# A change to a kernel

A Trainium2 kernel in Tile for eight cores. Each change is traced through the code before it is run; then its result is given, and at the end why.

## The inputs

From the reference program:

~~~python
kernel_name = 'mk_recurrent_d1_jaxref_r8_7c90e2'
~~~

The reference program's inputs, by name, type and shape, before any split over the cores:

~~~text
L0_attn_x: bfloat16 [4, 1024, 256]
L0_attn_q_w: bfloat16 [256, 256]
L0_attn_q_b: bfloat16 [256]
L0_attn_k_w: bfloat16 [256, 256]
L0_attn_k_b: bfloat16 [256]
L0_attn_v_w: bfloat16 [256, 256]
L0_attn_v_b: bfloat16 [256]
L0_attn_o_w: bfloat16 [256, 256]
L0_attn_o_b: bfloat16 [256]
L0_ffn_gate_w: bfloat16 [256, 8]
L0_ffn_fc1_w: bfloat16 [8, 256, 256]
L0_ffn_fc1_b: bfloat16 [8, 256]
L0_ffn_fc2_w: bfloat16 [8, 256, 256]
L0_ffn_fc2_b: bfloat16 [8, 256]
L0_ffn_alpha: bfloat16 [8]
~~~

## The kernel

This version passes the check below. Parts that the changes do not touch are left out, as marked.

~~~python
from contextlib import ExitStack
import concourse.bass as bass
from concourse import mybir
F32 = mybir.dt.float32
BF16 = mybir.dt.bfloat16
U32 = mybir.dt.uint32
ACTF = mybir.ActivationFunctionType
ALU = mybir.AluOpType
ENG = mybir.EngineType
AX = mybir.AxisListType
SHIFT = 25.0
HI = 75.0
LO = 68.0
EPS = 1e-5
def input_shard_spec():
    return {"L0_attn_x": (("core_a", "core_b"), None, None)}
def kernel(tc, ins, outs):
    nc = tc.nc
    out = outs[0]
    x = ins["L0_attn_x"]
    with ExitStack() as st:
        st.enter_context(nc.allow_low_precision(reason="bf16 operands, fp32 accumulation"))
        st.enter_context(nc.allow_non_contiguous_dma(reason="small bias loads"))
        sb = st.enter_context(tc.sbuf_pool(name="sb", bufs=1))
        wk = st.enter_context(tc.sbuf_pool(name="wk", bufs=2))
# ... lines 26 to 28 left out
        sm = st.enter_context(tc.psum_pool(name="sm", bufs=1))
        dram = st.enter_context(tc.tile_pool(name="dr", bufs=1, space=bass.MemoryType.DRAM))
# ... lines 31 to 33 left out
        xa = sb.tile([128, 8, 256], BF16, name="xa")
        wnat = {n: sb.tile([128, 2, 256], BF16, name=f"w{n}n") for n in "qkvo"}
        qraw = sb.tile([1, 4, 4, 16], BF16, name="qraw")
        kraw = sb.tile([1, 4, 4, 16], BF16, name="kraw")
        vcol = sb.tile([128, 2], BF16, name="vcol")
        obraw = sb.tile([1, 256], BF16, name="obraw")
        qA = sb.tile([128, 4, 4, 32], BF16, name="qA")
        kA = sb.tile([128, 4, 4, 32], BF16, name="kA")
        qR = sb.tile([128, 128], BF16, name="qR")
        kR = sb.tile([128, 128], BF16, name="kR")
        gwt = sb.tile([128, 2, 8], BF16, name="gwt")
        f1 = sb.tile([128, 8, 2, 256], BF16, name="f1")
        f2 = sb.tile([128, 8, 2, 256], BF16, name="f2")
        fb1 = sb.tile([128, 8, 2], BF16, name="fb1")
        alp = sb.tile([128, 8], BF16, name="alp")
        def load_x(eng, t):
            js = slice(2 * t, 2 * t + 2)
            eng.dma_start(out=xa[:, js, :], in_=xr[:, js, :])
        def load_w(eng, n):
            eng.dma_start(
                out=wnat[n][:],
                in_=ins[f"L0_attn_{n}_w"][:, :].rearrange("(c p) d -> p c d", p=128),
            )
        def load_f(eng, t_, n, e):
            eng.dma_start(
                out=t_[:, e : e + 4],
                in_=ins[f"L0_ffn_{n}_w"][e : e + 4].rearrange("e (c p) i -> p e c i", p=128),
            )
        epst = sb.tile([128, 1], F32, name="epst")
        nc.vector.memset(epst[:], EPS)
        dum = sb.tile([128, 1], F32, name="dum")
        nc.scalar.activation(out=dum[:], in_=epst[:], func=ACTF.Sqrt, bias=epst[:])
        load_x(nc.sync, 0)
        load_w(nc.sync, "q")
# ... lines 68 to 80 left out
        )
        def iota(ap, pat, base=0, cm=0):
            nc.gpsimd.iota(ap, pat, base=base, channel_multiplier=cm,
                           allow_small_or_imprecise_dtypes=True)
        pidx = sb.tile([128, 1], F32, name="pidx")
        idc = sb.tile([128, 128], F32, name="idc")
        jlo = sb.tile([128, 128], F32, name="jlo")
        irow = sb.tile([33, 128], F32, name="irow")
        thr = sb.tile([128, 1], F32, name="thr")
        par = sb.tile([128, 8], F32, name="par")
        mhalf = sb.tile([128, 4], F32, name="mhalf")
        hsrc = sb.tile([128, 2], F32, name="hsrc")
        wqT = sb.tile([128, 2, 16, 32], BF16, name="wqT")
        wkT = sb.tile([128, 2, 16, 32], BF16, name="wkT")
        VA = sb.tile([128, 8, 16, 32], BF16, name="VA")
        ones = sb.tile([128, 128], BF16, name="ones")
        cmb = sb.tile([128, 4, 32], BF16, name="cmb")
        cT = sb.tile([128, 4, 128], BF16, name="cT")
        fb2 = sb.tile([128, 256], BF16, name="fb2")
        obr = sb.tile([128, 256], BF16, name="obr")
        ident = sb.tile([128, 128], BF16, name="ident")
        hv = sb.tile([128, 1], F32, name="hv")
        perm = sb.tile([128, 128], BF16, name="perm")
        mA = sb.tile([128, 2, 128], BF16, name="mA")
        mB = sb.tile([128, 2, 64], BF16, name="mB")
        iota(pidx[:], [[0, 1]], cm=1)
        iota(idc[:], [[1, 128]])
        iota(jlo[:, 0:64], [[2, 64]])
        iota(jlo[:, 64:128], [[2, 64]], base=1)
        nc.gpsimd.memset(wqT[:], 0.0)
        nc.vector.memset(hsrc[:, 0:1], 0.0)
        nc.vector.memset(hsrc[:, 1:2], 1.0)
        nc.vector.memset(mhalf[:], -0.5)
        warmt = sb.tile([128, 512], BF16, name="warmt")
        nc.vector.memset(warmt[:], 0.0)
        nc.vector.memset(qA[:], 0.0)
        nc.vector.memset(kA[:], 0.0)
        nc.vector.memset(qR[:], 0.0)
        nc.vector.memset(kR[:], 0.0)
# ... lines 120 to 126 left out
        nc.vector.memset(kA[32:33, :, :, 0:1], -1.0)
        nc.vector.tensor_scalar(out=ident[:], in0=idc[:], scalar1=pidx[:], scalar2=None,
                                op0=ALU.is_equal)
        iota(irow[:], [[2, 128]])
        nc.gpsimd.memset(wkT[:], 0.0)
        nc.gpsimd.memset(VA[:, :, :, 0:1], 1.0)
        nc.gpsimd.memset(VA[:, :, :, 17:32], 0.0)
        for g in range(4):
            iota(thr[32 * g : 32 * g + 32, :], [[0, 1]], cm=4)
        iota(par[:], [[1, 8]])
        nc.gpsimd.memset(ones[:], 1.0)
        nc.gpsimd.memset(cmb[:], 0.0)
        nc.gpsimd.memset(cT[:], 0.0)
        nc.gpsimd.memset(fb2[:], 0.0)
        nc.gpsimd.memset(obr[:], 0.0)
        every = sb.tile([128, 4, 8, 256], BF16, name="every")
        cc = st.enter_context(
# ... lines 144 to 147 left out
        xo = sb.tile([128, 4, 256], BF16, name="xo")
# ... lines 149 to 162 left out
        def c_perm():
            nc.vector.tensor_copy(out=hv[:], in_=hsrc[:, bass.ds(h, 1)])
            nc.vector.tensor_scalar(out=jlo[:, 0:64], in0=jlo[:, 0:64], scalar1=hv[:],
                                    scalar2=None, op0=ALU.add)
            nc.vector.tensor_scalar(out=jlo[:, 64:128], in0=jlo[:, 64:128], scalar1=hv[:],
                                    scalar2=None, op0=ALU.subtract)
            nc.vector.tensor_scalar(out=perm[:], in0=jlo[:], scalar1=pidx[:], scalar2=None,
                                    op0=ALU.is_equal)
        def c_rows():
            nc.vector.tensor_copy(out=qR[32:33, :], in_=jlo[32:33, :])
            nc.vector.tensor_scalar(out=kR[32:33, :], in0=irow[32:33, :], scalar1=hv[32:33, :],
                                    scalar2=None, op0=ALU.add)
            nc.vector.tensor_copy(out=qA[0:1, :, :, 1:17], in_=qraw[:])
            nc.vector.tensor_scalar(out=kA[0:1, :, :, 1:17], in0=kraw[:], scalar1=0.25,
                                    scalar2=None, op0=ALU.mult)
        def mask_consts():
            for b in range(2):
                thb = sb.tile([128, 1], F32, name=f"thb{b}")
                nc.vector.tensor_scalar(out=thb[:], in0=thr[:], scalar1=2.0 * b, scalar2=hv[:],
                                        op0=ALU.add, op1=ALU.add)
                nc.vector.tensor_scalar(out=mB[:, b, :], in0=jlo[:, 0:64], scalar1=thb[:],
                                        scalar2=None, op0=ALU.is_equal)
                nc.vector.tensor_scalar(out=mA[:, b, :], in0=jlo[:], scalar1=thb[:],
                                        scalar2=-1.0e30, op0=ALU.is_gt, op1=ALU.mult)
        sel = sb.tile([128, 2, 4, 16], BF16, name="sel")
        inv = sb.tile([16, 4, 4, 2], F32, name="inv")
        lov = sb.tile([16, 4], F32, name="lov")
        mN = sb.tile([128, 2, 128], BF16, name="mN")
        mpad = sb.tile([128, 4, 4, 32], BF16, name="mpad")
        gm = sb.tile([16, 4, 4], F32, name="gm")
        mx0 = sb.tile([128, 2, 4, 4], F32, name="mx0")
        mx11 = sb.tile([128, 2, 4, 4], F32, name="mx11")
        gsqs = {}
        def guard_memsets():
            nc.gpsimd.memset(sel[:], 0.0)
            for g in range(4):
                for T in range(4):
                    c = 4 * T + g
                    nc.gpsimd.memset(sel[32 * g : 32 * g + 32, 0, T, c : c + 1], 1.0)
            nc.gpsimd.memset(inv[:], 0.0)
            for t in range(1, 4):
                for J in range(2 * t + 2):
                    if (t, J) != (1, 1):
                        lim = HI + SHIFT + max(0, 256 * t - 128 * J - 127)
                        nc.gpsimd.memset(inv[:, t, J // 2, J % 2 : J % 2 + 1], 1.0 / (lim * lim))
            nc.gpsimd.memset(lov[:, 0:1], 0.0)
            nc.gpsimd.memset(lov[:, 1:4], 1.0 / (LO - SHIFT))
            nc.gpsimd.memset(mpad[:], 0.0)
        def guard_consts():
            d1 = sb.tile([128, 2], F32, name="gd1")
            tok = sb.tile([128, 2], F32, name="tok")
            nc.vector.tensor_scalar(out=d1[:, 0:1], in0=thr[:], scalar1=4.0, scalar2=None,
                                    op0=ALU.is_ge)
            nc.vector.tensor_scalar(out=d1[:, 1:2], in0=thr[:], scalar1=64.0, scalar2=d1[:, 0:1],
                                    op0=ALU.is_le, op1=ALU.mult)
            nc.vector.tensor_scalar(out=sel[:, 0], in0=sel[:, 0], scalar1=d1[:, 1:2], scalar2=None,
                                    op0=ALU.mult)
            nc.vector.tensor_scalar(out=sel[:, 1], in0=sel[:, 0], scalar1=-1.0, scalar2=None,
                                    op0=ALU.mult)
            nc.vector.tensor_scalar(out=tok[:, 0:1], in0=pidx[:], scalar1=2.0, scalar2=hv[:],
                                    op0=ALU.mult, op1=ALU.add)
            nc.vector.tensor_scalar(out=tok[:, 1:2], in0=tok[:, 0:1], scalar1=-128.0, scalar2=None,
                                    op0=ALU.add)
            for b in range(2):
                nc.vector.tensor_scalar(out=mN[:, b, :], in0=jlo[:], scalar1=tok[:, b : b + 1],
                                        scalar2=-1.0e30, op0=ALU.is_gt, op1=ALU.mult)
        def guard_sq(t):
            gsq = gsqs[t] = wk.tile([128, 4, 512], BF16, name="gsq")
            js = slice(2 * t, 2 * t + 2)
            q = QT[:, :, js, :].rearrange("p t j c -> p t (j c)")
            e = nc.vector if t == 3 else nc.gpsimd
            e.tensor_tensor(out=gsq[:, :, 0:256], in0=q, in1=q, op=ALU.mult)
            e.tensor_tensor(out=gsq[:, :, 256:384], in0=KT[t][:], in1=KT[t][:], op=ALU.mult)
            for j in range(2):
                e.tensor_tensor(
                    out=gsq[:, :, 384 + 64 * j : 448 + 64 * j], in0=QT[:, :, 2 * t + j, 0:64],
                    in1=KT[t][:, :, 64 * j : 64 * j + 64], op=ALU.mult)
        def guard_pe(t):
            gp = sm.tile([16, 4, 128], F32, name="oacc", tag="oacc")
            for T in range(4):
                for s_, a, b in ((0, 0, 3), (1, 3, 4)):
                    nc.tensor.matmul(
                        out=gp[:, a:b, :], lhsT=sel[:, s_, T, :],
                        rhs=gsqs[t][:, T, 128 * a : 128 * b], start=T == 0 and s_ == 0,
                        stop=T == 3, skip_group_check=True)
            nc.vector.tensor_reduce(out=gm[:, t, :], in_=gp[:], axis=AX.X, op=ALU.max)
        def flag_out(name, terms):
            fp = sm.tile([1, 1], F32, name="oacc", tag="oacc")
            for i, (v, n) in enumerate(terms):
                nc.tensor.matmul(out=fp[:], lhsT=v[:], rhs=ones[0:n, 0:1], start=i == 0,
                                 stop=i == len(terms) - 1)
            f = sb.tile([1, 1], U32, name=name)
            nc.vector.tensor_scalar(out=f[:], in0=fp[:], scalar1=1.0, scalar2=None, op0=ALU.min)
            return f
        def guard_flag():
            cs = sb.tile([16, 36], F32, name="cs")
            c4 = cs[:, 0:32].rearrange("p (t c j) -> p t c j", t=4, c=4)
            bc = [16, 4, 4, 2]
            nc.vector.tensor_tensor(
                out=c4, in0=gm[:, :, 2:3].unsqueeze(3).to_broadcast(bc),
                in1=gm[:, :, 0:2].unsqueeze(1).to_broadcast(bc), op=ALU.mult)
            nc.vector.tensor_tensor(out=c4, in0=c4, in1=inv[:], op=ALU.mult)
            nc.vector.tensor_tensor(out=cs[:, 32:36], in0=gm[:, :, 3], in1=lov[:], op=ALU.mult)
            cm = sb.tile([16, 1], F32, name="cm")
            nc.vector.tensor_reduce(out=cm[:], in_=cs[:], axis=AX.X, op=ALU.max)
            v16 = sb.tile([16, 1], BF16, name="v16")
            nc.vector.tensor_scalar(out=v16[:], in0=cm[:], scalar1=1.0, scalar2=None,
                                    op0=ALU.is_gt)
            m11 = sb.tile([128, 1], F32, name="m11")
            nc.vector.tensor_reduce(out=m11[:], in_=mx11[:, 1], axis=AX.XY, op=ALU.max)
            v128 = sb.tile([128, 1], BF16, name="v128")
            nc.vector.tensor_scalar(out=v128[:], in0=m11[:], scalar1=HI + 128.0, scalar2=None,
                                    op0=ALU.is_gt)
            return flag_out("flgA", [(v128, 128), (v16, 16)])
        def max_half(t, J, gp, mx):
            s_ = big.tile([128, 2, 512], F32, name="big", tag="big")
            for T in range(4):
                for g2 in range(2):
                    g = 2 * gp + g2
                    nc.tensor.matmul(
                        out=s_[:, g2, 128 * T : 128 * T + 128],
                        lhsT=KT[t][32 * g : 32 * g + 32, T, :],
                        rhs=QT[32 * g : 32 * g + 32, T, J, :], start=T == 0,
                        stop=T == 3 and J < 2 * t, tile_position=(32 * g, 0),
                        skip_group_check=True)
            if J >= 2 * t:
                for g2 in range(2):
                    nc.tensor.matmul(
                        out=s_[:, g2, :].rearrange("p (t c) -> p t c", t=4), lhsT=ident[:],
                        rhs=mN[:, J - 2 * t, :].unsqueeze(1).to_broadcast([128, 4, 128]),
                        start=False, stop=True, skip_group_check=True)
            nc.vector.tensor_reduce(
                out=mx[:, J, 2 * gp : 2 * gp + 2, :],
                in_=s_[:].rearrange("p g (t c) -> p g t c", t=4), axis=AX.X, op=ALU.max)
        def max_apply(t, mx, kp):
            m = mx[:, 0]
            if t:
                nc.vector.tensor_scalar(out=m, in0=m, scalar1=-256.0 * t, scalar2=None, op0=ALU.add)
            for J in range(1, 2 * t + 2):
                nc.vector.scalar_tensor_tensor(out=m, in0=mx[:, J], scalar=128.0 * J - 256.0 * t,
                                               in1=m, op0=ALU.add, op1=ALU.max)
            nc.vector.tensor_scalar(out=mpad[:, :, :, 18].rearrange("p t g -> p g t"), in0=m,
                                    scalar1=-1.0, scalar2=None, op0=ALU.mult)
            for T in range(4):
                nc.tensor.matmul(out=kp[:, T, :], lhsT=mpad[:, T].rearrange("p g d -> p (g d)"),
                                 rhs=ident[:], start=True, stop=True)
            nc.vector.tensor_tensor(out=KT[t][:], in0=KT[t][:], in1=kp, op=ALU.add)
        def true_max(t):
            nb = 2 * t + 2
            mx = sb.tile([128, nb, 4, 4], F32, name=f"mx{t}")
            for g in range(4):
                for T in range(4):
                    for J in range(0, nb, 4):
                        n = min(4, nb - J)
                        s_ = sm.tile([128, n, 128], F32, name="oacc", tag="oacc")
                        nc.tensor.matmul(
                            out=s_[:], lhsT=KT[t][32 * g : 32 * g + 32, T, :],
                            rhs=QT[32 * g : 32 * g + 32, T, J : J + n, :], start=True, stop=True,
                            tile_position=(32 * g, 0))
                        if J + n == nb:
                            nc.vector.tensor_tensor(out=s_[:, n - 2 : n, :], in0=s_[:, n - 2 : n, :],
                                                    in1=mN[:], op=ALU.add)
                        nc.vector.tensor_reduce(out=mx[:, J : J + n, g, T], in_=s_[:], axis=AX.X,
                                                op=ALU.max)
            kp = sm.tile([128, 4, 128], F32, name="oacc", tag="oacc")
            max_apply(t, mx, kp[:])
        def if_flag(f):
            rv = nc.values_load(f[0:1, 0:1], engines=[ENG.PE, ENG.DVE], min_val=0, max_val=1)
            with tc.If(rv == 1):
                for t in (1, 2, 3):
                    true_max(t)
        CQ = sb.tile([128, 4, 128], F32, name="CQ")
        CK = sb.tile([128, 4, 128], F32, name="CK")
        def cq_ck():
            for A, r, C, tag in ((qA, qR, CQ, "mm"), (kA, kR, CK, "oacc")):
                cp = sm.tile([128, 4, 128], F32, name=tag, tag=tag)
                for T in range(4):
                    nc.tensor.matmul(out=cp[:, T, :], lhsT=A[:, T].rearrange("o g d -> o (g d)"),
                                     rhs=r[:], start=True, stop=True)
                nc.scalar.activation(out=C[:], in_=cp[:], func=ACTF.Copy)
        wvT = sb.tile([128, 2, 256], BF16, name="wvT")
        woT = sb.tile([128, 2, 256], BF16, name="woT")
        def wtrans(n):
            tag = "mm" if n in "qo" else "oacc"
            ps = sm.tile([128, 2, 256], BF16, name=tag, tag=tag)
            for oc in range(2):
                for kc in range(2):
                    nc.tensor.transpose(
                        out=ps[:, kc, oc * 128 : (oc + 1) * 128],
                        in_=wnat[n][:, oc, kc * 128 : (kc + 1) * 128],
                        identity=ident[:],
                    )
            return ps
        def wev(n, ps):
            if n in "qk":
                nc.scalar.activation(
                    out=(wqT if n == "q" else wkT)[:, :, :, 1:17],
                    in_=ps[:].rearrange("p c (h d) -> p c h d", d=16),
                    func=ACTF.Copy, scale=1.0 if n == "q" else 0.25,
                )
            else:
                nc.scalar.activation(out=(wvT if n == "v" else woT)[:], in_=ps[:], func=ACTF.Copy)
        def fold_bias():
            bp = sm.tile([1, 256], F32, name="mm", tag="mm")
            for kc in range(2):
                nc.tensor.matmul(out=bp[:], lhsT=vcol[:, kc : kc + 1], rhs=woT[:, kc, :],
                                 start=kc == 0, stop=kc == 1)
            nc.vector.tensor_tensor(out=obr[0:1, :], in0=bp[:], in1=obraw[:], op=ALU.add)
        xn = sb.tile([128, 8, 256], BF16, name="xn")
        xnT = sb.tile([128, 2, 8, 128], BF16, name="xnT")
        QT = sb.tile([128, 4, 8, 128], BF16, name="QT")
        KT = [sb.tile([128, 4, 128], BF16, name=f"KT{t}") for t in range(4)]
        lnb = {}
        def ln_stats(t):
            st6 = lnp.tile([128, 2, 6], F32, name="st6")
            mv = lnp.tile([128, 2, 2], F32, name="mv")
            rs = lnp.tile([128, 2], F32, name="rs")
            for i in range(2):
                nc.vector.bn_stats(out=st6[:, i, :], in_=xa[:, 2 * t + i, :])
            for i in range(2):
                nc.vector.bn_aggr(out=mv[:, i, :], in_=st6[:, i, :])
            nc.scalar.activation(out=rs[:], in_=mv[:, :, 1], func=ACTF.Sqrt, bias=epst[:])
            lnb[t] = (mv, rs)
        def ln_apply(t):
            mv, rs = lnb[t]
            nc.vector.reciprocal(out=rs[:], in_=rs[:])
            for i in range(2):
                nc.vector.tensor_scalar(
                    out=xn[:, 2 * t + i, :], in0=xa[:, 2 * t + i, :], scalar1=mv[:, i, 0:1],
                    scalar2=rs[:, i : i + 1], op0=ALU.subtract, op1=ALU.mult,
                )
        def trans(t):
            ps = big.tile([128, 2, 2, 128], F32, name="big", tag="big")
            for kc in range(2):
                for i in range(2):
                    nc.tensor.matmul(
                        out=ps[:, kc, i, :], lhsT=xn[:, 2 * t + i, kc * 128 : (kc + 1) * 128],
                        rhs=perm[:], start=True, stop=True,
                    )
            nc.scalar.activation(out=xnT[:, :, 2 * t : 2 * t + 2, :], in_=ps[:], func=ACTF.Copy)
        qps = {}
        kvs = {}
        def q_mm(t):
            qp = qps[t] = big.tile([128, 4, 256], F32, name="big", tag="big")
            for T in range(4):
                for kc in range(2):
                    nc.tensor.matmul(
                        out=qp[:, T, :], lhsT=wqT[:, kc, 4 * T : 4 * T + 4, :],
                        rhs=xnT[:, kc, 2 * t : 2 * t + 2, :], start=kc == 0, stop=kc == 1,
                    )
        def q_ev(t):
            nc.vector.tensor_tensor(
                out=QT[:, :, 2 * t : 2 * t + 2, :],
                in0=qps[t][:].rearrange("p t (j c) -> p t j c", j=2),
                in1=CQ[:].unsqueeze(2).to_broadcast([128, 4, 2, 128]), op=ALU.add)
        def kv_mm(t):
            kv = kvs[t] = big.tile([128, 2, 512], F32, name="big", tag="big")
            kp = kv[:, 0].rearrange("p (t c) -> p t c", t=4)
            for T in range(4):
                for kc in range(2):
                    nc.tensor.matmul(
                        out=kp[:, T, :], lhsT=wkT[:, kc, 4 * T : 4 * T + 4, :],
                        rhs=xnT[:, kc, 2 * t : 2 * t + 2, 0:64], start=kc == 0, stop=kc == 1,
                    )
            vp = kv[:, 1].rearrange("p (j c) -> p j c", j=2)
            for i in range(2):
                for kc in range(2):
                    nc.tensor.matmul(
                        out=vp[:, i, :], lhsT=xnT[:, kc, 2 * t + i, :], rhs=wvT[:, kc, :],
                        start=kc == 0, stop=kc == 1,
                    )
        def k_ev(t):
            nc.vector.tensor_tensor(
                out=KT[t][:], in0=kvs[t][:, 0].rearrange("p (t c) -> p t c", t=4),
                in1=CK[:], op=ALU.add)
        def v_ev(t):
            nc.scalar.activation(
                out=VA[:, 2 * t : 2 * t + 2, :, 1:17],
                in_=kvs[t][:, 1].rearrange("p (j h d) -> p j h d", j=2, d=16), func=ACTF.Copy)
        def warm(n):
            wp = big.tile([128, 2, 512], F32, name="big", tag="big")
            for i in range(n):
                nc.tensor.matmul(out=wp[:, 0, :], lhsT=warmt[:, 0:128], rhs=warmt[:],
                                 start=True, stop=True)
        xoT = sb.tile([128, 2, 512], BF16, name="xoT")
        G = sb.tile([128, 8, 512], BF16, name="G")
        fb1f = sb.tile([128, 8, 2], F32, name="fb1f")
        def router_pe():
            ps = big.tile([128, 2, 512], F32, name="big", tag="big")
            for kc in range(2):
                for J in range(8):
                    nc.tensor.matmul(
                        out=ps[:, kc, 64 * J : 64 * J + 64],
                        lhsT=xa[:, J, kc * 128 : (kc + 1) * 128], rhs=perm[:, 0:64],
                        start=True, stop=True)
            nc.scalar.activation(out=xoT[:], in_=ps[:], func=ACTF.Copy)
        def router_lg():
            lgp = sm.tile([128, 5, 8], F32, name="mm", tag="mm")
            for t in range(4):
                for kc in range(2):
                    nc.tensor.matmul(out=lgp[:, t, :], lhsT=xoT[:, kc, 128 * t : 128 * t + 128],
                                     rhs=gwt[:, kc, :], start=kc == 0, stop=kc == 1)
            for kc in range(2):
                nc.tensor.matmul(out=lgp[:, 4, :], lhsT=ones[:], rhs=gwt[:, kc, :],
                                 start=kc == 0, stop=kc == 1)
            return lgp
        def fb1c():
            nc.vector.tensor_copy(out=fb1f[:], in_=fb1[:])
        def router_stats():
            st2 = sb.tile([128, 4, 6], F32, name="st2")
            mv2 = sb.tile([128, 4, 2], F32, name="mv2")
            rs2 = sb.tile([128, 4], F32, name="rs2")
            for t in range(4):
                nc.vector.bn_stats(out=st2[:, t, :], in_=xo[:, t, :])
            for t in range(4):
                nc.vector.bn_aggr(out=mv2[:, t, :], in_=st2[:, t, :])
            nc.vector.tensor_scalar(out=rs2[:], in0=mv2[:, :, 1], scalar1=EPS, scalar2=None,
                                    op0=ALU.add)
            nc.gpsimd.tensor_tensor(out=rs2[:], in0=rs2[:], in1=mhalf[:], op=ALU.pow)
            return mv2, rs2
        def router_dve(lgp, rst):
            mv2, rs2 = rst
            gs = sb.tile([128, 8], F32, name="gs")
            nc.vector.tensor_copy(out=gs[:], in_=lgp[:, 4, :])
            lg = sb.tile([128, 4, 8], F32, name="lg")
            nmg = sb.tile([128, 4, 8], F32, name="nmg")
            bc = [128, 4, 8]
            nc.gpsimd.tensor_tensor(out=nmg[:], in0=gs[:].unsqueeze(1).to_broadcast(bc),
                                    in1=mv2[:, :, 0:1].to_broadcast(bc), op=ALU.mult)
            nc.vector.tensor_tensor(out=lg[:], in0=lgp[:, 0:4, :], in1=nmg[:], op=ALU.subtract)
            return lg, rs2, bc
        def router_dve1(r):
            lg, rs2, bc = r
            nc.vector.tensor_tensor(out=lg[:], in0=lg[:],
                                    in1=rs2[:].unsqueeze(2).to_broadcast(bc), op=ALU.mult)
            mx = sb.tile([128, 4, 8], F32, name="mx")
            mi = sb.tile([128, 4, 8], U32, name="mi")
            for t in range(4):
                nc.vector.max(out=mx[:, t, :], in_=lg[:, t, :])
            for t in range(4):
                nc.vector.max_index(out=mi[:, t, :], in_max=mx[:, t, :], in_values=lg[:, t, :])
            mif = sb.tile([128, 4, 2], F32, name="mif")
            nc.vector.tensor_copy(out=mif[:], in_=mi[:, :, 0:2])
            dl = sb.tile([128, 4], F32, name="dl")
            ex = sb.tile([128, 4], F32, name="ex")
            w12 = sb.tile([128, 4, 2], F32, name="w12")
            nc.gpsimd.tensor_tensor(out=dl[:], in0=mx[:, :, 1], in1=mx[:, :, 0], op=ALU.subtract)
            oh = sb.tile([128, 4, 2, 8], F32, name="oh")
            bc4 = [128, 4, 2, 8]
            nc.vector.tensor_tensor(
                out=oh[:], in0=par[:].unsqueeze(1).unsqueeze(1).to_broadcast(bc4),
                in1=mif[:].unsqueeze(3).to_broadcast(bc4), op=ALU.is_equal)
            return lg, oh, dl, ex, w12, bc, bc4
        def router_exp(r):
            nc.scalar.activation(out=r[3][:], in_=r[2][:], func=ACTF.Tanh, scale=0.5)
        def router_dve2(r):
            lg, oh, dl, ex, w12, bc, bc4 = r
            for k in range(2):
                nc.gpsimd.tensor_scalar(out=w12[:, :, k], in0=ex[:], scalar1=k - 0.5, scalar2=0.5,
                                        op0=ALU.mult, op1=ALU.add)
            nc.gpsimd.tensor_tensor(out=oh[:], in0=oh[:],
                                    in1=w12[:].unsqueeze(3).to_broadcast(bc4), op=ALU.mult)
            nc.gpsimd.tensor_tensor(out=lg[:], in0=oh[:, :, 0, :], in1=oh[:, :, 1, :], op=ALU.add)
            nc.gpsimd.tensor_tensor(out=cmb[:, :, 0:8], in0=lg[:],
                                    in1=alp[:].unsqueeze(1).to_broadcast(bc), op=ALU.mult)
        def router_out():
            cps = sm.tile([32, 4, 128], BF16, name="mm", tag="mm")
            for t in range(4):
                nc.tensor.transpose(out=cps[:, t, :], in_=cmb[:, t, :], identity=ident[:])
            nc.vector.tensor_copy(out=cT[0:32], in_=cps[:])
            cd = dram.tile([8, 512], BF16, name="cd")
            nc.sync.dma_start(out=cd[:], in_=cT[0:8].rearrange("p t c -> p (t c)"))
            for e in range(0, 8, 4):
                nc.sync.dma_start(out=G[:, e : e + 4], in_=cd[e : e + 4, :].partition_broadcast(128))
        hT = sb.tile([128, 8, 2, 512], BF16, name="hT")
        def ffn1(e):
            hp = big.tile([128, 2, 512], F32, name="big", tag="big")
            for ic in range(2):
                for kc in range(2):
                    nc.tensor.matmul(
                        out=hp[:, ic, :], lhsT=f1[:, e, kc, ic * 128 : (ic + 1) * 128],
                        rhs=xnT[:, kc, :, 0:64], start=kc == 0, stop=kc == 1,
                    )
            for ic in range(2):
                nc.scalar.activation(out=hT[:, e, ic, :], in_=hp[:, ic, :], func=ACTF.Gelu,
                                     bias=fb1f[:, e, ic : ic + 1])
        def hmul(e):
            nc.vector.tensor_tensor(
                out=hT[:, e], in0=hT[:, e], in1=G[:, e].unsqueeze(1).to_broadcast([128, 2, 512]),
                op=ALU.mult)
        gt = sb.tile([128, 4, 256], F32, name="gt")
        def ffn2(a):
            box = {}
            def first(i):
                if i == 0:
                    box["fp"] = sm.tile([128, 2, 256], F32, name="mm", tag="mm")
                nc.tensor.matmul(out=box["fp"][:, i, :], lhsT=cT[:, 2 * a + i, :], rhs=fb2[:],
                                 start=i == 0, stop=False, skip_group_check=True)
            def mid(i, e, ic):
                c = 128 * (2 * a + i)
                nc.tensor.matmul(
                    out=box["fp"][:, i, :], lhsT=hT[:, e, ic, c : c + 128], rhs=f2[:, e, ic, :],
                    start=False, stop=e == 7 and ic == 1, skip_group_check=True)
            def last():
                th = wk.tile([128, 2, 256], F32, name="th")
                nc.scalar.activation(out=th[:], in_=box["fp"][:], func=ACTF.Tanh, scale=0.5)
                nc.vector.scalar_tensor_tensor(out=gt[:, 2 * a : 2 * a + 2, :], in0=th[:],
                                               scalar=1.0, in1=box["fp"][:], op0=ALU.add,
                                               op1=ALU.mult)
            l = [lambda i=i: first(i) for i in range(2)]
            for e in range(8):
                for ic in range(2):
                    for i in range(2):
                        l.append(lambda i=i, e=e, ic=ic: mid(i, e, ic))
            l.append(last)
            return l
        oaccs = {}
        Ps = {}
        aTs = {}
        def qk_exp(t, J):
            imm = float(128 * J - 256 * t)
            odd = J == 2 * t + 1
            w = 64 if odd else 128
            lo = 128 - w
            P = pb.tile([128, 4, 4, 128], BF16, name="P")
            Ps[t, J] = P
            for gp in range(2):
                s = big.tile([128, 2, 512], F32, name="big", tag="big")
                for T in range(4):
                    for g2 in range(2):
                        g = 2 * gp + g2
                        nc.tensor.matmul(
                            out=s[:, g2, T * w : T * w + w],
                            lhsT=QT[32 * g : 32 * g + 32, T, J, :],
                            rhs=KT[t][32 * g : 32 * g + 32, T, lo:128],
                            start=T == 0, stop=T == 3 and J < 2 * t,
                            tile_position=(32 * g, 0), skip_group_check=True,
                        )
                if J >= 2 * t:
                    for b in range(2):
                        for g2 in range(2):
                            g = 2 * gp + g2
                            nc.tensor.matmul(
                                out=s[:, g2, 0 : 4 * w].rearrange(
# ... lines 607 to 617 left out
        def pv(t, J):
            if J == 0:
                oaccs[t] = sm.tile([128, 4, 128], F32, name="oacc", tag="oacc")
            P = Ps.pop((t, J))
            lo = 64 if J == 2 * t + 1 else 0
            for T in range(4):
                for g in range(4):
                    nc.tensor.matmul(
                        out=oaccs[t][32 * g : 32 * g + 32, T, lo:128],
                        lhsT=VA[:, J, 4 * T + g, :], rhs=P[:, g, T, lo:128],
                        start=J == 0 and T == 0, stop=J == 2 * t + 1,
                        tile_position=(0, 32 * g), skip_group_check=True)
        def ev_o(t):
            os_ = wk.tile([128, 4, 128], BF16, name="os")
            nc.vector.tensor_copy(out=os_[:], in_=oaccs[t][:])
            return os_
        def norm(os_, tag):
            tp = sm.tile([128, 4, 4, 32], BF16, name=tag, tag=tag)
            for T in range(4):
                nc.tensor.transpose(out=tp[:, T].rearrange("p g d -> p (g d)"), in_=os_[:, T, :],
                                    identity=ident[:])
            rc = wk.tile([128, 4, 4, 1], F32, name="rc")
            nc.vector.reciprocal(out=rc[:], in_=tp[:, :, :, 0:1])
            at = wk.tile([128, 16, 16], BF16, name="at")
            nc.vector.tensor_tensor(out=at[:].rearrange("p (t g) d -> p t g d", t=4),
                                    in0=tp[:, :, :, 1:17],
                                    in1=rc[:].to_broadcast([128, 4, 4, 16]), op=ALU.mult)
            return at
        def trans_o(t, at, tag):
            aps = sm.tile([128, 2, 128], BF16, name=tag, tag=tag)
            atf = at[:].rearrange("p h d -> p (h d)")
            for kc in range(2):
                nc.tensor.transpose(out=aps[:, kc, :], in_=atf[:, kc * 128 : (kc + 1) * 128],
                                    identity=ident[:])
            aTs[t] = sb.tile([128, 2, 128], BF16, name=f"aT{t}")
            nc.vector.tensor_copy(out=aTs[t][:], in_=aps[:])
        def final(t, n, k):
            sp = sm.tile([128, n, 256], F32, name="mm", tag="mm")
            for i in range(n):
                nc.tensor.matmul(out=sp[:, i, :], lhsT=ones[:], rhs=obr[:], start=i == 0,
                                 stop=False, skip_group_check=True)
                for kc in range(2):
                    nc.tensor.matmul(out=sp[:, i, :], lhsT=aTs[t + i][:, kc, :], rhs=woT[:, kc, :],
                                     start=False, stop=kc == 1, skip_group_check=True)
            ts = slice(t, t + n)
            v = wk.tile([128, n, 256], F32, name="v")
            nc.vector.scalar_tensor_tensor(out=v[:], in0=gt[:, ts, :], scalar=0.5, in1=sp[:],
                                           op0=ALU.mult, op1=ALU.mult)
            ot = sb.tile([128, n, 256], BF16, name=f"ot{t}")
            nc.vector.tensor_tensor(out=ot[:], in0=v[:], in1=xo[:, ts, :], op=ALU.add)
            ev = every[:, ts] if n == 1 else every[:, ts].rearrange("p t r d -> p r t d")
            src = ot[:, 0, :] if n == 1 else ot[:]
            inc = 0
            for i in range(n):
# ... lines 672 to 707 left out
        trans(2)
        v_ev(0)
        guard_sq(0)
        q_ev(1)
        kv_mm(1)
        k_ev(1)
        router_pe()
        trans(3)
        v_ev(1)
        q_mm(2)
        rst = router_stats()
        lgp = router_lg()
        q_ev(2)
        fb1c()
        ffn1(0)
        rr = router_dve(lgp, rst)
        rr = router_dve1(rr)
        kv_mm(2)
        v_ev(2)
        k_ev(2)
        guard_consts()
        max_half(1, 1, 0, mx11)
        ffn1(1)
        router_exp(rr)
        router_dve2(rr)
        guard_sq(1)
        q_mm(3)
        q_ev(3)
        max_half(1, 1, 1, mx11)
        ffn1(2)
        kv_mm(3)
        v_ev(3)
        k_ev(3)
        guard_pe(0)
        router_out()
        guard_sq(2)
        guard_sq(3)
        ffn1(3)
        mask_consts()
        po = wtrans("o")
        wev("o", po)
        guard_pe(1)
        ffn1(4)
        fold_bias()
        guard_pe(3)
        hmul(0)
        ffn1(5)
        hmul(1)
        ffn1(6)
        guard_pe(2)
        fA = guard_flag()
        hmul(2)
        ffn1(7)
        hmul(3)
        fa, fb = ffn2(1), ffn2(0)
        def fill(l, n):
            for _ in range(min(n, len(l))):
                l.pop(0)()
        fill(fa, 18)
        if_flag(fA)
        for e in range(4, 8):
            hmul(e)
        units = [(t, J) for t in (2, 3, 1, 0) for J in range(2 * t + 2)]
        pieces = [(0, J, gp, mx0) for J in range(2) for gp in range(2)]
        pend = []
        stage = {}
        for k, (t, J) in enumerate(units):
            qk_exp(t, J)
            pend.append((t, J))
            if k in (4, 6, 8, 10):
                max_half(*pieces.pop(0))
            if k == 12:
                kp = big.tile([128, 4, 128], F32, name="big", tag="big")
                max_apply(0, mx0, kp[:])
            fill(fa if k < 3 else fb, 6 if k < 3 else 4)
            done = False
            if stage:
                tt = stage["t"]
                tag = "oacc" if tt == 2 else "mm"
                if stage["n"] == 1:
                    stage["at"] = norm(stage["os"], tag)
                    stage["n"] = 2
                    done = tt == 2
                else:
                    trans_o(tt, stage["at"], tag)
                    stage = {}
            if not done:
                for i in range(2):
                    if len(pend) > 1:
                        u = pend.pop(0)
                        pv(*u)
# ... lines 799 to 810 left out
        final(1, 1, 1)
        at = norm(os_, "oacc")
        trans_o(0, at, "oacc")
        final(0, 1, 2)
~~~

## The check

Each version is built for the chip and then run in the instruction-level simulator with its race detector on. The run must end, and the outputs must be finite and agree with the reference within bounds. A version can fail by a data race, a semaphore race, a deadlock, NaN or inf, wrong values, a read of memory that it has not written, or a refusal by the build. The simulator fills memory that was never written with NaN and refuses most reads of bytes that still belong to an earlier tile. Tile gives a tile its slot at its first write; tiles of one tag take their slots in the order in which the code first writes them, while other ready work may be reordered; a deadlock over slots is found when the kernel is built.

## Change 1, to the kernel above

~~~diff
--- before.py
+++ after.py
@@ -88,7 +88,6 @@
         irow = sb.tile([33, 128], F32, name="irow")
         thr = sb.tile([128, 1], F32, name="thr")
         par = sb.tile([128, 8], F32, name="par")
-        mhalf = sb.tile([128, 4], F32, name="mhalf")
         hsrc = sb.tile([128, 2], F32, name="hsrc")
         wqT = sb.tile([128, 2, 16, 32], BF16, name="wqT")
         wkT = sb.tile([128, 2, 16, 32], BF16, name="wkT")
@@ -110,7 +109,6 @@
         nc.gpsimd.memset(wqT[:], 0.0)
         nc.vector.memset(hsrc[:, 0:1], 0.0)
         nc.vector.memset(hsrc[:, 1:2], 1.0)
-        nc.vector.memset(mhalf[:], -0.5)
         warmt = sb.tile([128, 512], BF16, name="warmt")
         nc.vector.memset(warmt[:], 0.0)
         nc.vector.memset(qA[:], 0.0)
@@ -184,21 +182,19 @@
                                         scalar2=None, op0=ALU.is_equal)
                 nc.vector.tensor_scalar(out=mA[:, b, :], in0=jlo[:], scalar1=thb[:],
                                         scalar2=-1.0e30, op0=ALU.is_gt, op1=ALU.mult)
-        sel = sb.tile([128, 2, 4, 16], BF16, name="sel")
-        inv = sb.tile([16, 4, 4, 2], F32, name="inv")
-        lov = sb.tile([16, 4], F32, name="lov")
+        sel = sb.tile([128, 2, 32], BF16, name="sel")
+        inv = sb.tile([128, 4, 4, 2], F32, name="inv")
+        lov = sb.tile([128, 4], F32, name="lov")
         mN = sb.tile([128, 2, 128], BF16, name="mN")
         mpad = sb.tile([128, 4, 4, 32], BF16, name="mpad")
-        gm = sb.tile([16, 4, 4], F32, name="gm")
+        gm = sb.tile([128, 4, 4], F32, name="gm")
         mx0 = sb.tile([128, 2, 4, 4], F32, name="mx0")
         mx11 = sb.tile([128, 2, 4, 4], F32, name="mx11")
         gsqs = {}
         def guard_memsets():
             nc.gpsimd.memset(sel[:], 0.0)
             for g in range(4):
-                for T in range(4):
-                    c = 4 * T + g
-                    nc.gpsimd.memset(sel[32 * g : 32 * g + 32, 0, T, c : c + 1], 1.0)
+                nc.gpsimd.memset(sel[32 * g : 32 * g + 32, 0, g : g + 1], 1.0)
             nc.gpsimd.memset(inv[:], 0.0)
             for t in range(1, 4):
                 for J in range(2 * t + 2):
@@ -238,42 +234,35 @@
                     out=gsq[:, :, 384 + 64 * j : 448 + 64 * j], in0=QT[:, :, 2 * t + j, 0:64],
                     in1=KT[t][:, :, 64 * j : 64 * j + 64], op=ALU.mult)
         def guard_pe(t):
-            gp = sm.tile([16, 4, 128], F32, name="oacc", tag="oacc")
-            for T in range(4):
-                for s_, a, b in ((0, 0, 3), (1, 3, 4)):
-                    nc.tensor.matmul(
-                        out=gp[:, a:b, :], lhsT=sel[:, s_, T, :],
-                        rhs=gsqs[t][:, T, 128 * a : 128 * b], start=T == 0 and s_ == 0,
-                        stop=T == 3, skip_group_check=True)
+            gp = sm.tile([128, 4, 128], F32, name="oacc", tag="oacc")
+            for s_, a, b in ((0, 0, 3), (1, 3, 4)):
+                for T in range(4):
+                    nc.tensor.matmul(
+                        out=gp[32 * T : 32 * T + 32, a:b, :], lhsT=sel[:, s_, :],
+                        rhs=gsqs[t][:, T, 128 * a : 128 * b], start=s_ == 0, stop=True,
+                        tile_position=(0, 32 * T), skip_group_check=True)
             nc.vector.tensor_reduce(out=gm[:, t, :], in_=gp[:], axis=AX.X, op=ALU.max)
-        def flag_out(name, terms):
-            fp = sm.tile([1, 1], F32, name="oacc", tag="oacc")
-            for i, (v, n) in enumerate(terms):
-                nc.tensor.matmul(out=fp[:], lhsT=v[:], rhs=ones[0:n, 0:1], start=i == 0,
-                                 stop=i == len(terms) - 1)
-            f = sb.tile([1, 1], U32, name=name)
-            nc.vector.tensor_scalar(out=f[:], in0=fp[:], scalar1=1.0, scalar2=None, op0=ALU.min)
-            return f
         def guard_flag():
-            cs = sb.tile([16, 36], F32, name="cs")
+            cs = sb.tile([128, 38], F32, name="cs")
             c4 = cs[:, 0:32].rearrange("p (t c j) -> p t c j", t=4, c=4)
-            bc = [16, 4, 4, 2]
+            bc = [128, 4, 4, 2]
             nc.vector.tensor_tensor(
                 out=c4, in0=gm[:, :, 2:3].unsqueeze(3).to_broadcast(bc),
                 in1=gm[:, :, 0:2].unsqueeze(1).to_broadcast(bc), op=ALU.mult)
             nc.vector.tensor_tensor(out=c4, in0=c4, in1=inv[:], op=ALU.mult)
             nc.vector.tensor_tensor(out=cs[:, 32:36], in0=gm[:, :, 3], in1=lov[:], op=ALU.mult)
-            cm = sb.tile([16, 1], F32, name="cm")
-            nc.vector.tensor_reduce(out=cm[:], in_=cs[:], axis=AX.X, op=ALU.max)
-            v16 = sb.tile([16, 1], BF16, name="v16")
-            nc.vector.tensor_scalar(out=v16[:], in0=cm[:], scalar1=1.0, scalar2=None,
-                                    op0=ALU.is_gt)
-            m11 = sb.tile([128, 1], F32, name="m11")
-            nc.vector.tensor_reduce(out=m11[:], in_=mx11[:, 1], axis=AX.XY, op=ALU.max)
-            v128 = sb.tile([128, 1], BF16, name="v128")
-            nc.vector.tensor_scalar(out=v128[:], in0=m11[:], scalar1=HI + 128.0, scalar2=None,
-                                    op0=ALU.is_gt)
-            return flag_out("flgA", [(v128, 128), (v16, 16)])
+            nc.vector.tensor_reduce(out=cs[:, 36:37], in_=cs[:, 0:36], axis=AX.X, op=ALU.max)
+            nc.vector.tensor_reduce(out=cs[:, 37:38], in_=mx11[:, 1], axis=AX.XY, op=ALU.max)
+            nc.vector.tensor_scalar(out=cs[:, 37:38], in0=cs[:, 37:38], scalar1=HI + 128.0,
+                                    scalar2=None, op0=ALU.is_gt)
+            vio = sb.tile([128, 1], BF16, name="vio")
+            nc.vector.tensor_scalar(out=vio[:], in0=cs[:, 36:37], scalar1=1.0,
+                                    scalar2=cs[:, 37:38], op0=ALU.is_gt, op1=ALU.add)
+            fp = sm.tile([1, 1], F32, name="oacc", tag="oacc")
+            nc.tensor.matmul(out=fp[:], lhsT=vio[:], rhs=ones[:, 0:1], start=True, stop=True)
+            f = sb.tile([1, 1], U32, name="flag")
+            nc.vector.tensor_scalar(out=f[:], in0=fp[:], scalar1=1.0, scalar2=None, op0=ALU.min)
+            return f
         def max_half(t, J, gp, mx):
             s_ = big.tile([128, 2, 512], F32, name="big", tag="big")
             for T in range(4):
@@ -476,9 +465,7 @@
                 nc.vector.bn_stats(out=st2[:, t, :], in_=xo[:, t, :])
             for t in range(4):
                 nc.vector.bn_aggr(out=mv2[:, t, :], in_=st2[:, t, :])
-            nc.vector.tensor_scalar(out=rs2[:], in0=mv2[:, :, 1], scalar1=EPS, scalar2=None,
-                                    op0=ALU.add)
-            nc.gpsimd.tensor_tensor(out=rs2[:], in0=rs2[:], in1=mhalf[:], op=ALU.pow)
+            nc.scalar.activation(out=rs2[:], in_=mv2[:, :, 1], func=ACTF.Sqrt, bias=epst[:])
             return mv2, rs2
         def router_dve(lgp, rst):
             mv2, rs2 = rst
@@ -487,7 +474,8 @@
             lg = sb.tile([128, 4, 8], F32, name="lg")
             nmg = sb.tile([128, 4, 8], F32, name="nmg")
             bc = [128, 4, 8]
-            nc.gpsimd.tensor_tensor(out=nmg[:], in0=gs[:].unsqueeze(1).to_broadcast(bc),
+            nc.vector.reciprocal(out=rs2[:], in_=rs2[:])
+            nc.vector.tensor_tensor(out=nmg[:], in0=gs[:].unsqueeze(1).to_broadcast(bc),
                                     in1=mv2[:, :, 0:1].to_broadcast(bc), op=ALU.mult)
             nc.vector.tensor_tensor(out=lg[:], in0=lgp[:, 0:4, :], in1=nmg[:], op=ALU.subtract)
             return lg, rs2, bc
@@ -506,7 +494,7 @@
             dl = sb.tile([128, 4], F32, name="dl")
             ex = sb.tile([128, 4], F32, name="ex")
             w12 = sb.tile([128, 4, 2], F32, name="w12")
-            nc.gpsimd.tensor_tensor(out=dl[:], in0=mx[:, :, 1], in1=mx[:, :, 0], op=ALU.subtract)
+            nc.vector.tensor_tensor(out=dl[:], in0=mx[:, :, 1], in1=mx[:, :, 0], op=ALU.subtract)
             oh = sb.tile([128, 4, 2, 8], F32, name="oh")
             bc4 = [128, 4, 2, 8]
             nc.vector.tensor_tensor(
@@ -518,12 +506,12 @@
         def router_dve2(r):
             lg, oh, dl, ex, w12, bc, bc4 = r
             for k in range(2):
-                nc.gpsimd.tensor_scalar(out=w12[:, :, k], in0=ex[:], scalar1=k - 0.5, scalar2=0.5,
+                nc.vector.tensor_scalar(out=w12[:, :, k], in0=ex[:], scalar1=k - 0.5, scalar2=0.5,
                                         op0=ALU.mult, op1=ALU.add)
-            nc.gpsimd.tensor_tensor(out=oh[:], in0=oh[:],
+            nc.vector.tensor_tensor(out=oh[:], in0=oh[:],
                                     in1=w12[:].unsqueeze(3).to_broadcast(bc4), op=ALU.mult)
-            nc.gpsimd.tensor_tensor(out=lg[:], in0=oh[:, :, 0, :], in1=oh[:, :, 1, :], op=ALU.add)
-            nc.gpsimd.tensor_tensor(out=cmb[:, :, 0:8], in0=lg[:],
+            nc.vector.tensor_tensor(out=lg[:], in0=oh[:, :, 0, :], in1=oh[:, :, 1, :], op=ALU.add)
+            nc.vector.tensor_tensor(out=cmb[:, :, 0:8], in0=lg[:],
                                     in1=alp[:].unsqueeze(1).to_broadcast(bc), op=ALU.mult)
         def router_out():
             cps = sm.tile([32, 4, 128], BF16, name="mm", tag="mm")
@@ -547,7 +535,7 @@
                 nc.scalar.activation(out=hT[:, e, ic, :], in_=hp[:, ic, :], func=ACTF.Gelu,
                                      bias=fb1f[:, e, ic : ic + 1])
         def hmul(e):
-            nc.vector.tensor_tensor(
+            (nc.gpsimd if e >= 6 else nc.vector).tensor_tensor(
                 out=hT[:, e], in0=hT[:, e], in1=G[:, e].unsqueeze(1).to_broadcast([128, 2, 512]),
                 op=ALU.mult)
         gt = sb.tile([128, 4, 256], F32, name="gt")
@@ -711,6 +699,7 @@
         q_ev(1)
         kv_mm(1)
         k_ev(1)
+        guard_sq(1)
         router_pe()
         trans(3)
         v_ev(1)
@@ -722,50 +711,49 @@
         ffn1(0)
         rr = router_dve(lgp, rst)
         rr = router_dve1(rr)
+        guard_consts()
         kv_mm(2)
         v_ev(2)
         k_ev(2)
-        guard_consts()
-        max_half(1, 1, 0, mx11)
+        guard_sq(2)
         ffn1(1)
         router_exp(rr)
-        router_dve2(rr)
-        guard_sq(1)
         q_mm(3)
         q_ev(3)
-        max_half(1, 1, 1, mx11)
+        router_dve2(rr)
+        max_half(1, 1, 0, mx11)
         ffn1(2)
         kv_mm(3)
         v_ev(3)
         k_ev(3)
+        router_out()
+        guard_sq(3)
+        max_half(1, 1, 1, mx11)
+        ffn1(3)
         guard_pe(0)
-        router_out()
-        guard_sq(2)
-        guard_sq(3)
-        ffn1(3)
-        mask_consts()
         po = wtrans("o")
         wev("o", po)
+        ffn1(4)
         guard_pe(1)
-        ffn1(4)
         fold_bias()
+        mask_consts()
+        ffn1(5)
+        guard_pe(2)
+        ffn1(6)
         guard_pe(3)
-        hmul(0)
-        ffn1(5)
-        hmul(1)
-        ffn1(6)
-        guard_pe(2)
+        ffn1(7)
         fA = guard_flag()
-        hmul(2)
-        ffn1(7)
-        hmul(3)
+        for e in range(4):
+            hmul(e)
+        hmul(6)
+        hmul(7)
         fa, fb = ffn2(1), ffn2(0)
         def fill(l, n):
             for _ in range(min(n, len(l))):
                 l.pop(0)()
         fill(fa, 18)
         if_flag(fA)
-        for e in range(4, 8):
+        for e in range(4, 6):
             hmul(e)
         units = [(t, J) for t in (2, 3, 1, 0) for J in range(2 * t + 2)]
         pieces = [(0, J, gp, mx0) for J in range(2) for gp in range(2)]
~~~

### Trace

1. The diff, in order.
- `mhalf` and its memset go.
- `sel` becomes [128,2,32]; `inv`, `lov`, `gm` grow from 16 to 128 partitions; four `sel` memsets replace sixteen.
- `guard_pe`: `gp` becomes [128,4,128] on tag `oacc`, with one column tile per T.
- `flag_out` is folded into `guard_flag`; `cs` is [128,38], with `vio` and `fp` on `oacc`.
- Router: `pow` becomes a ScalarE Sqrt plus a DVE reciprocal; `nmg`, `dl`, `w12`, `oh`, `lg`, `cmb` move from GpSimd to DVE.
- `hmul` runs on GpSimd for e of 6 and 7.
- Calls move, among them `guard_sq(1)`, `guard_sq(2)`, `guard_consts`, both `max_half` calls, `router_dve2`, `router_out`, `mask_consts`, the `guard_pe` calls and the `hmul` calls. Tags touched: `gsq`, `oacc`, `mm`, `big`.

2. Removed names. `mhalf` was read only by the deleted `pow`, in the printed lines. `flag_out` had one caller, also deleted. No printed use is left dangling.

3. Contents of `sel`. All is memset to 0, then rows 32g..32g+31, column g, of plane 0 become 1. `guard_consts` multiplies plane 0 by `d1[:, 1:2]`. `thr` holds 4i at row 32g+i, so `d1` is 1 for i of 1 to 16, which are the head-dimension rows. Plane 1 is minus plane 0. Columns 4 to 31 stay zero. `sel[:, 0]` is now [128,32] on both sides of each `tensor_scalar`, so shapes agree. The call of `guard_memsets` is in lines left out; no printed call stands between the old place of `guard_consts` and line 707, so it was already ahead of the printed stretch and is ahead of the new place too.

4. `guard_pe` by hand. For s_=0, T=0: `out=gp[0:32, 0:3, :]`, lhsT [128,32], rhs `gsq[:, 0, 0:384]`, N=384, `start` true, `tile_position=(0, 0)`. T=1 writes rows 32 to 63 at (0,32); T=3 writes 96 to 127 at (0,96). Output start partition equals the column tile each time. Then s_=1 writes column block 3 (384 to 511) of each quadrant with `start` false.
Question: does block 3 add onto an earlier tile's bytes? The Trainium skill's PSUM page says a first_mm matmul clears the bits of the whole 2 KiB bank over the quadrants it writes. The s_=0 matmul of quadrant T cleared block 3's bits there, and matmuls run in program order, so the s_=1 matmul overwrites. A start in quadrant T=1 does not touch quadrant 0. All 128 rows × 512 columns are written before the reduce: M is 32 per tile and four tiles fill it.

5. Could two matmuls on different column tiles collide in one bank? All four sit on row tile 0 with K=128, and the same page allows different column tiles to write one bank on disjoint partitions. The DVE reduce reads the whole tile after all eight writers; Tile orders that.

6. Values. Old row 4T+g becomes row 32T+g with the same 16-row sum. The other 28 rows of each quadrant give 0 (or −0). `gm[:, t, :]` is [128,4]. Products with `inv` and `lov`, both now full height by `memset(inv[:])` and the `lov` memsets, are 0 in the idle rows, not above 1. No spurious flag arises.

7. `guard_flag`. `cs[:, 0:32]`, `cs[:, 32:36]`, then the reduce over 0:36 into 36:37 (disjoint), and the reduce of `mx11[:, 1]` into 37:38, so all 38 columns are written before use. Both `max_half(1, 1, gp, mx11)` calls come earlier, so plane 1 is complete; all four `guard_pe` calls come earlier, so `gm` is complete. `vio` = (cs36 > 1) + cs37, each 0 or 1: 0, 1 or 2, exact in bf16. The scalar pair is an immediate and an fp32 [128,1] pointer. `fp` sums 128 values, at most 256, and `min` 1 gives 0 or 1, inside `max_val=1`. The old or of two conditions is preserved.

8. Slots of `gsq`: `wk` has two. First-write order is 0, 1, 2, 3. `guard_sq(2)` now stands before `guard_pe(0)`, and `guard_sq(3)` before both `guard_pe(0)` and `guard_pe(1)`. Question: is there a cycle?
- gsq2 needs the matmuls of `guard_pe(0)`. Those need gsq0, `sel` and the `oacc` slot, none of which needs gsq2.
- gsq3 needs `guard_pe(1)` done too. That needs gsq1 and `oacc`, freed by `guard_pe(0)`'s reduce on DVE.
- `guard_pe(2)` needs gsq2; `guard_pe(3)` needs gsq3.

`oacc` order is pe0, pe1, pe2, pe3, `fp`, consistent with that chain. The old order, pe3 before pe2, also gave way to this one.

9. The DVE side of that chain: `guard_sq(3)` is written on DVE ahead of `guard_pe(0)`'s reduce. If DVE kept code order strictly, gsq3 would wait for pe1's matmuls, which wait for the `oacc` slot that the reduce behind gsq3 frees: a cycle. Tile fixes only the first-write order within a tag, and the pe0 reduce writes `gm`, which is not a first write held behind `gsq`. It is ready work and may go first. The same holds for the `max_half(1, 1, 1)` reduce, which frees `big`. So the dependency graph plus tag orders is acyclic, though it rests on reordering.

10. `mm` order: `lgp`, `cps`, `wtrans("o")`, `fold_bias`, `ffn2`. `cps` needs `cmb`, from `router_dve2`, now placed ahead of `router_out` and after `router_exp`; nothing there needs a later `mm` tile. `big` order: `ffn1(1)`, `q_mm(3)`, `max_half`, `ffn1(2)`, `kv_mm(3)`, `max_half`, `ffn1(3)`. Each is freed by its own evacuation, none of which reads a `gsq` tile. `max_half(1, 1, 0)` reads `QT` and `KT[1]`, written earlier in code.

11. Moved reads. `guard_sq(1)` follows `q_ev(1)` and `k_ev(1)`; `guard_sq(2)` follows `q_ev(2)` and `k_ev(2)`; `guard_sq(3)` follows the pair for 3. `fold_bias` follows `wev("o")`. `mask_consts` still precedes the `qk_exp` loop (`qk_exp` is partly left out).

12. Router arithmetic. `rs2` = Sqrt(var + `epst`), then reciprocal in `router_dve`, before `router_dve1` multiplies. `ln_stats` and `ln_apply` use that same pair. A positive row factor leaves the top-two choice unchanged. The moved DVE operations take SBUF fp32 operands of equal broadcast shapes; the only bf16 output is `cmb`. `dl` precedes `router_exp`, which precedes `w12`.

13. `hmul(6)` and `hmul(7)` on GpSimd touch `hT` and `G`, both SBUF, so the ban on PSUM is not met. They follow `ffn1(7)` and `router_out`. `fill(fa, 18)` is 2 + 16 pieces, e of 0 to 3, which `range(4)` covers; e of 4 and 5 are multiplied before the loop's fills, and 6 and 7 earlier still. Each expert is scaled exactly once. Different Q7 cores read only their own partitions here, so the skill's GPSIMD warning about another core's writes does not bite.

14. Space. `sel` shrinks by 128 bytes per partition, several small tiles vanish, and `gp` keeps one 2 KiB bank; nothing grows meaningfully.

15. Weighing. No unwritten read, illegal operand or wrong index was found. The riskiest new access is the first write of `gsqs[2]` and `gsqs[3]` ahead of the `guard_pe` calls that free their slots. It closes on `guard_pe(0)` needing only `gsqs[0]`, `sel` and an already freeable `oacc`. The residual risk is a slot deadlock at build. The forecast is a pass.

Verdict before the run: it passes the check (chance of passing: 85 in 100).

### Result

The version deadlocked.

~~~text
concourse.bass_interp.DeadlockException: Deadlock detected!
Tile gsq_638 (needed by I-639, InstTensorTensor from kernel.py::230) is waiting for a slot of tag 'gsq' (without tag= or offset=, a tile's tag is its name) of pool 'wk' (bufs=2); all of that tag's slots are held by gsq_446, gsq_568.
Tile oacc_683 (needed by I-684, InstMatmult from kernel.py::240) is waiting for a slot of tag 'oacc' (without tag= or offset=, a tile's tag is its name) of pool 'sm' (bufs=1); all of that tag's slots are held by oacc_660.
If the tiles on a line above must be live at the same time, raise bufs= for their tag or give some of them another tag.
Core 0, ins I-640, InstTensorTensor from kernel.py::231 deadlocked waiting for instruction I-639, InstTensorTensor from kernel.py::230 to start in instruction I-640
Core 0, ins I-641, InstTensorTensor from kernel.py::233 deadlocked waiting for instruction I-640, InstTensorTensor from kernel.py::231 to start in instruction I-641
Core 0, ins I-642, InstTensorTensor from kernel.py::233 deadlocked waiting for instruction I-641, InstTensorTensor from kernel.py::233 to start in instruction I-642
Core 0, ins I-652, InstTensorReduce from kernel.py::283 deadlocked waiting for instruction I-642, InstTensorTensor from kernel.py::233 to start in instruction I-652
Core 0, ins I-669, InstTensorReduce from kernel.py::244 deadlocked waiting for instruction I-652, InstTensorReduce from kernel.py::283 to start in instruction I-669
Core 0, ins I-685, InstMatmult from kernel.py::240 deadlocked waiting for instruction I-684, InstMatmult from kernel.py::240 to start in instruction I-685
Core 0, ins I-686, InstMatmult from kernel.py::240 deadlocked waiting for instruction I-685, InstMatmult from kernel.py::240 to start in instruction I-686
Core 0, ins I-687, InstMatmult from kernel.py::240 deadlocked waiting for instruction I-684, InstMatmult 
~~~

## Trying a fix

Step 9 found this cycle but let reordering excuse it. `gsq_638` is `gsqs[3]`; `oacc_683` waits behind `oacc_660`, whose reduce I-669 follows I-652 and I-642 on DVE. `guard_sq(3)` must follow `guard_pe(1)`, the slot's last reader.

~~~diff
--- before.py
+++ after.py
@@ -728,5 +728,4 @@
         k_ev(3)
         router_out()
-        guard_sq(3)
         max_half(1, 1, 1, mx11)
         ffn1(3)
@@ -736,4 +735,5 @@
         ffn1(4)
         guard_pe(1)
+        guard_sq(3)
         fold_bias()
         mask_consts()
~~~

The reduces of `max_half(1, 1, 1, mx11)` and `guard_pe(0)` now precede `guard_sq(3)` on DVE, so `oacc` is freed, `guard_pe(1)` runs and `gsqs[1]` is released. `guard_pe(3)` still follows the write. No tile is added. `guard_sq(2)` still waits on the later `guard_pe(0)`, but it sits on GpSimd, where no printed work stands between that `guard_pe(0)` needs. A hidden fault elsewhere is the remaining risk. Chance of passing: 88 in 100.

The patched version passed the check.

The run confirms that moving `guard_sq(3)` behind `guard_pe(1)` cures the deadlock; the patched version was not run on a chip. "must follow `guard_pe(1)`" is too strong: the passing kernel writes `guard_sq(3)` before `guard_pe(1)`, with `guard_pe(0)` ahead of both. The patch gives up the early place of `guard_sq(3)`. `guard_sq(2)` still precedes `guard_pe(0)`, but needs no mend for this check.

## Why change 1 failed

The first write of `gsqs[3]` waits for the matmuls of `guard_pe(1)` to release `gsqs[1]`, and these wait for the `gm` reduce of `guard_pe(0)` to free `oacc`. In the messages that waiting write also holds back the VectorE work ordered behind it, this reduce included. No data links the `max_half(1, 1, 1, mx11)` reduce to the `gm` reduce, so only issue order joins them. In the passing kernel `guard_pe(0)` stood before `guard_sq(3)`, so its reduce could free `oacc` first.

On a chip. The build stops while the instructions are being ordered, so no program exists and nothing reaches a chip.

The trace in hindsight. Step 9 dismissed the cycle with "It is ready work and may go first". It read "may be reordered" as a promise, which nothing printed gave, and said itself that the result "rests on reordering".

Step 8 counted only data and slot edges, so its freedom from cycles was incomplete. It noted that `guard_sq(3)` came before `guard_pe(0)`, but not what this did to the order on VectorE. Step 10 said of the `big` tiles that none of the evacuations reads a `gsq` tile. That is true, but the `max_half(1, 1, 1, mx11)` reduce is queued behind the stalled write of one. Step 15 named the first writes of `gsqs[2]` and `gsqs[3]` as the risk but closed it on what `guard_pe(0)` needs to start, not on what its reduce needs to finish. Step 12 said that the moved DVE operations take fp32 operands, but the one that writes `cmb` reads `alp`, which is BF16; this had no part in the failure, since the patched version keeps it and passed. The patched version kept the changed router, guard and `hmul` code and passed, so the place of one call decided the result.

To carry over. When calls are moved around a tile from a small shared tag, add each engine's code order to the slot graph and ask whether the instruction that waits for the slot stands ahead, on its engine, of one that the release of that slot depends on, directly or through other engines and tags. Where that code order is fixed, as in a `manual_schedule` region, treat reordering as no rescue from such a cycle.
